# A change to a kernel

A Trainium2 kernel in raw Bass. Each change is traced through the code before it is run; then its result is given, and at the end why.

## The inputs

The reference program's inputs, by name, type and shape:

~~~text
L0_attn_embeddings: float32 [8, 512, 128]
L0_attn_Wq: float32 [16, 128, 8]
L0_attn_bq: float32 [16, 8]
L0_attn_Wk: float32 [16, 128, 8]
L0_attn_bk: float32 [16, 8]
L0_attn_Wv: float32 [16, 128, 8]
L0_attn_bv: float32 [16, 8]
L0_attn_Wo: float32 [128, 128]
L0_attn_bo: float32 [128]
L0_ffn_gate_w: float32 [8, 128]
L0_ffn_gate_b: float32 [8]
L0_ffn_w1: float32 [8, 128, 176]
L0_ffn_b1: float32 [8, 176]
L0_ffn_w3: float32 [8, 128, 176]
L0_ffn_b3: float32 [8, 176]
L0_ffn_w2: float32 [8, 176, 128]
L0_ffn_b2: float32 [8, 128]
L0_ffn_sw1: float32 [128, 176]
L0_ffn_sb1: float32 [176]
L0_ffn_sw3: float32 [128, 176]
L0_ffn_sb3: float32 [176]
L0_ffn_sw2: float32 [176, 128]
L0_ffn_sb2: float32 [128]
L0_c: float32 [8, 128]
L0_wmod: float32 [128, 768]
L1_attn_W_qkv: float32 [128, 384]
L1_attn_b_qkv: float32 [384]
L1_attn_W_proj: float32 [128, 128]
L1_attn_b_proj: float32 [128]
L1_ffn_W_fc: float32 [512, 128]
L1_ffn_W_proj: float32 [128, 512]
L1_c: float32 [8, 128]
L1_wmod: float32 [128, 768]
~~~

## The kernel

This version passes the check below. Parts that the changes do not touch are left out, as marked.

~~~python
from contextlib import ExitStack
import concourse.bass as bass
from concourse import mybir
F32 = mybir.dt.float32
F32R = mybir.dt.float32r
BF16 = mybir.dt.bfloat16
U32 = mybir.dt.uint32
ALU = mybir.AluOpType
ACT = mybir.ActivationFunctionType
AX = mybir.AxisListType
P = 128
NBATCH, SEQ, D = 8, 512, 128
HEADS, DK = 16, 8
TILES = SEQ // P
GROUP = 4
GROUPS = HEADS // GROUP
# ... lines 17 to 23 left out
HPAD = HTILES * P
# ... lines 25 to 43 left out
    at, where = 0, {}
# ... lines 45 to 61 left out
def semaphores(nc, ctx, phase, names):
    return {n: ctx.enter_context(nc.semaphore(f"{phase}_{n}")) for n in names.split()}
# ... lines 64 to 67 left out
def setup_phase(nc, dram, sb):
    x, ident = sb["x"], sb["ident"]
    with ExitStack() as ctx:
        def tile(name, shape, dt=F32):
            return ctx.enter_context(nc.sbuf_tensor(name, shape, dt))
# ... lines 73 to 80 left out
        ps = ctx.enter_context(nc.psum_tensor("setup_ps", [P, 3, 512], F32))
        fb = ctx.enter_context(nc.psum_tensor("setup_front", [P, 4, 512], F32))
        s = semaphores(nc, ctx, "su", "c x0 wmod columns load zero ident tanh sil mm mods scaled chain vp bop")
        front = sb["at"][0]
        s["apart"] = sb["apart"]
        block = ctx.enter_context(nc.Block())
        @block.sync
        def _(sp):
            sp.dma_start(cT[:], dram["c"]).then_inc(s["c"], 16)
            sp.dma_start(x[:, 0:SEQ].rearrange("p (t d) -> p t d", t=TILES),
                         dram["x"][0].rearrange("(t p) d -> p t d", p=P)).then_inc(s["x0"], 16)
            sp.dma_start(wmod[:], dram["wmod"]).then_inc(s["wmod"], 16)
            sp.dma_start(sb["columns"][:], dram["columns"]).then_inc(s["columns"], 16)
            front_rows(sp, dram, sb, 0, 0, front["const"])
            for name in ("maskq", "maskk"):
                sp.dma_start(sb[name][:], dram[name]).then_inc(front["const"], 16)
            sp.dma_start(x[:, SEQ:2 * SEQ].rearrange("p (t d) -> p t d", t=TILES),
                         dram["x"][1].rearrange("(t p) d -> p t d", p=P)).then_inc(sb["x1"], 16)
            sp.dma_start(sb["rows"][:], dram["rows"].partition_broadcast(P)).then_inc(s["load"], 16)
# ... lines 100 to 169 left out
        def _(v):
# ... lines 171 to 209 left out
            v.wait_ge(front["p1"], 1)
            v.tensor_copy(parts["k1"][:], full[:]).then_inc(front["p1"], 1)
            v.wait_ge(front["p1"], 2)
            v.wait_ge(front["p2"], 1)
            v.tensor_tensor(parts["k2"][:], full[:], parts["k1"][:], ALU.subtract).then_inc(front["p2"], 1)
# ... lines 215 to 225 left out
def finish_gather(sp, sb, s, b):
    sp.wait_ge(s["oev"], GROUPS * (b + 1))
    if b > 0:
        sp.wait_ge(s["ctx"], b)
    sp.dma_start(sb["den"][:], sb["Oev"][DENS::VW, :, :]).then_inc(s["compact"], 16)
    sp.dma_start(sb["ctxN"][:], sb["Oev"][0::VW // DK, :, :]).then_inc(s["gath"], 16)
def finish_recip(v, sb, s, b):
    v.wait_ge(s["compact"], 16 * (b + 1))
    if b > 0:
        v.wait_ge(s["rdram"], 16 * b)
    v.reciprocal(sb["rden"][:], sb["den"][:]).then_inc(s["rden"], 1)
def finish_spread(sp, sb, s, b):
    sp.wait_ge(s["rden"], b + 1)
    if b > 0:
        sp.wait_ge(s["dden"], 16 * GROUP * b)
    sp.dma_start(sb["rdram"], sb["rden"][:]).then_inc(s["rdram"], 16)
    sp.wait_ge(s["rdram"], 16 * (b + 1))
    for i in range(GROUP):
        sp.dma_start(sb["denB"][DK * GROUPS * i:DK * GROUPS * (i + 1), :],
                     sb["rdram"][GROUPS * i:GROUPS * (i + 1), :].unsqueeze(0).to_broadcast([DK, GROUPS, SEQ]))\
          .then_inc(s["dden"], 16)
def finish_context(v, sb, s, b):
    v.wait_ge(s["gath"], 16 * (b + 1))
    v.wait_ge(s["dden"], 16 * GROUP * (b + 1))
    v.tensor_tensor(sb["ctxT"][:], sb["ctxN"][:], sb["denB"][:], ALU.mult).then_inc(s["ctx"], 1)
def finish_weights(p, sb, s, layer, b):
    if b > 0:
        p.wait_ge(s["xup"], b)
    gate = sb[f"gateA{layer}"]
    p.tensor_tensor(sb["wog"][:], sb[f"wo{layer}"], gate[:, b, :], ALU.mult).then_inc(s["wog"], 1)
    p.tensor_tensor(sb["brow"][:], sb["bopB"][:, layer, :], gate[:, b, :], ALU.mult).then_inc(s["brow"], 1)
    p.wait_ge(s["brow"], b + 1)
    xb = sb["x"][:, b * SEQ:(b + 1) * SEQ].rearrange("p (t d) -> p t d", t=TILES)
    p.tensor_tensor(xb, xb, both(sb["brow"][:], TILES), ALU.add).then_inc(s["wog"], 1)
def finish_project(pe, sb, s, b, bank):
    pe.wait_ge(s["ctx"], b + 1)
    pe.wait_ge(s["wog"], 2 * (b + 1))
    for t in range(TILES):
        last = pe.matmul(bank[:, t * P:(t + 1) * P], sb["ctxT"][:, t * P:(t + 1) * P], sb["wog"][:],
                         start=True, stop=True)
    return last
def finish_add(v, sb, s, b, bank):
    xb = sb["x"][:, b * SEQ:(b + 1) * SEQ]
    v.tensor_tensor(xb, xb, bank, ALU.add).then_inc(s["xup"], 1)
# ... lines 270 to 314 left out
def front_v(nc, sb, s, n, src):
    nc.scalar.activation(sb["VP"][:, n % 2, :, :, 0::VW // DK], src.rearrange("p (t h d) -> p t h d", t=TILES, h=HEADS),
                         ACT.Copy).then_inc(s["s_read"], 1)
def front_split(p, sb, s, which, n):
# ... lines 319 to 322 left out
    p.tensor_scalar(parts[f"{which}1"][:], full[:], 1.0, 0.0, ALU.mult, ALU.add).then_inc(s["p1"], 1)
    p.wait_ge(s["p1"], k)
    p.tensor_tensor(parts[f"{which}2"][:], full[:], parts[f"{which}1"][:], ALU.subtract).then_inc(s["p2"], 1)
def front_rows(sp, dram, sb, layer, half, sem):
    for r in range(2):
        sp.dma_start(sb["QP"][6 + r::DK, half], dram[f"spareq{layer}"][r]).then_inc(sem, 16)
        sp.dma_start(sb["KP"][6 + r::DK, half], dram[f"sparek{layer}"][r]).then_inc(sem, 16)
def front_stack(sp, sb, s, which, n, read):
    k = 2 * n + (1 + which)
    for part in range(3):
        if part == 0:
            sp.wait_ge(s["s_read"], read)
        elif part == 1:
            sp.wait_ge(s["p1"], k)
        else:
            sp.wait_ge(s["p2"], k)
# ... lines 339 to 342 left out
def lead_scores(pe, sb, s, m, out):
    G, t = divmod(m, 2 * TILES)
# ... lines 345 to 356 left out
def lead_reduce(v, sb, s, m, src):
    G, t = divmod(m, 2 * TILES)
    v.wait_ge(s["m_fill"], m + 1)
    v.tensor_reduce(sb["mx"][:, G % 2, :, t % 2, t // 2], src, AX.X, ALU.max).then_inc(s["m_read"], 1)
def group_shifts(p, sb, s, G, shift):
    top = sb["mx"][:, G % 2].rearrange("p c a t -> p (c a t)")
    nm32, nmx = sb["nm32"], sb["nmx"]
    p.tensor_scalar(nm32[:, G % 2, :], top, -1.0, shift, ALU.mult, ALU.add)
    p.tensor_scalar(nmx[:, G % 2, 0, :], top, -1.0, shift, ALU.mult, ALU.add).then_inc(s["nm0"], 1)
    p.wait_ge(s["nm0"], G + 1)
    p.tensor_tensor(nmx[:, G % 2, 1, :], nm32[:, G % 2, :], nmx[:, G % 2, 0, :], ALU.subtract).then_inc(s["nmx"], 1)
def group_rows(sp, sb, s, G):
    b, g = divmod(G, GROUPS)
# ... lines 370 to 372 left out
def scaled_values(p, sb, s, n, read):
    p.wait_ge(s["s_read"], read)
    cols = sb["VD"][:, n % 2, :, :, 0::VW // DK]
    p.tensor_tensor(cols, sb["VP"][:, n % 2, 0:TILES - 1, :, 0::VW // DK],
                    sb["decay"][:].unsqueeze(1).unsqueeze(3).to_broadcast([P, TILES - 1, HEADS, DK]),
                    ALU.mult).then_inc(s["vd"], 1)
def attention_phase(nc, dram, sb, layer):
    causal = layer == 0
    ph = f"at{layer}"
    VP, Oev = sb["VP"], sb["Oev"]
    QP, KP, idb = sb["QP"], sb["KP"], sb["idb"]
    with ExitStack() as ctx:
        def tile(name, shape, dt=F32):
            return ctx.enter_context(nc.sbuf_tensor(f"{ph}_{name}", shape, dt))
        if causal:
            E0 = tile("E0", [P, 2, GROUP, SEQ])
            E13 = tile("E13", [P, 2, GROUP, SEQ])
            E2 = tile("E2", [P, 2, 2, SEQ])
            maskq, maskk = sb["maskq"], sb["maskk"]
        else:
            E = tile("E", [P, TILES, GROUP, SEQ])
            VD, factor, decay = sb["VD"], sb["factor"], sb["decay"]
        mx, nm32, nmx, nrow = (sb[n] for n in ("mx", "nm32", "nmx", "nrow"))
        def bank(name, n=1):
            return ctx.enter_context(nc.psum_tensor(f"{ph}_{name}", [P, n, 512], F32))
        Mb, Sb, Ob = bank("Mb", 4), bank("Sb", 3), bank("Ob")
        s = sb["attention"] = sb["at"][layer]
        ex, spk = sb["ex"], sb["sp"]
        pk = [s["stackedq"], s["stackedk"]]
        mrow = [s[f"rows{g}"] for g in range(GROUPS)]
        block = ctx.enter_context(nc.Block())
        last_b = NBATCH - 1
        ALLG = NBATCH * GROUPS
        BPG = 6 if causal else 8
        LEAD = 11 if causal else LEAD1
        START = -LEAD if causal else 0
        BPB = BPG * GROUPS
        BEATS = BPB * NBATCH
# ... lines 411 to 416 stand in the diff
                   10: ((2, 256, 512),), 11: ((3, 0, 256),), 12: ((3, 256, 512),)})
        NCH = sum(len(c) for c in CHUNKS.values())
        OEV_AT = max(CHUNKS)
        END = BEATS + OEV_AT - BPG + 1
        NEXT_FILLS = {(6, 16): "eln", (6, 20): "elog", (7, 10): "erw"} if causal else {(6, 20): "sln"}
        EARLY = {-2: "ln", 1: "q", 4: "k"} if causal else {0: "ln", 3: "q", 6: "k"}
        FIRST = 2
        UNITS = 3 if causal else 4
        UNIT_OF = {0: 0, 1: 1, 3: 1, 2: 2} if causal else {0: 0, 1: 1, 2: 2, 3: 3}
        CH_DONE = (2, 4, 5) if causal else (2, 4, 6, 8)
        def slots_S(beat):
            if not 0 <= beat < BEATS:
                return []
            G, t = divmod(beat, BPG)
            if causal and t >= 4:
                return [("exp", G, t, t - 4)]
            return [("exp", G, t, 0), ("exp", G, t, 1)]
        def fills(beat):
            out = []
            if (beat + 4) % BPG == 0 and 0 <= (beat + 4) // BPG < ALLG:
                out.append(("max", (beat + 4) // BPG))
            n, at = divmod(beat, BPB)
            if beat in EARLY:
                out.append((EARLY[beat], 1))
            for name, when, lead in (("ln", LN_AT, 2), ("q", Q_AT, 2), ("k", K_AT, 2), ("v", V_AT, 1)):
                if at == when and (FIRST if lead == 2 else 1) <= n + lead <= last_b:
                    out.append((name, n + lead))
            if (n, at) in NEXT_FILLS:
                out.append((NEXT_FILLS[(n, at)], 0))
            return out
        def chunks(beat):
            return [(beat - off) // BPG for off in CHUNKS if (beat - off) % BPG == 0 and 0 <= (beat - off) // BPG < ALLG], \
                   [off for off in CHUNKS if (beat - off) % BPG == 0 and 0 <= (beat - off) // BPG < ALLG]
        def out_of(beat):
            n, at = divmod(beat, BPB)
            return n - 1 if at == OUT_AT and 1 <= n <= last_b else None
        def m_of(beat):
            m = beat + LEAD
            return divmod(m, BPG) if 0 <= m < BPG * ALLG else None
# ... lines 456 to 458 left out
        if not causal:
            s_slot[("max", 0)] = len(s_slot)
            for m in range(LEAD):
                m_slot[("max",) + divmod(m, BPG)] = m
        for beat in range(START, END):
            for name in slots_S(beat) + fills(beat):
                s_slot[name] = len(s_slot)
            if m_of(beat) is not None:
                m_slot[("max",) + m_of(beat)] = len(m_slot)
            if out_of(beat) is not None:
                m_slot[("out", out_of(beat))] = len(m_slot)
        def done_S(b):
            G = GROUPS * (b + 1) - 1
            return s_slot[("exp", G, BPG - 1, 1)] + 1
        @block.tensor
        def _(pe):
# ... lines 475 to 491 left out
            def max_T(G):
                out = open_S(("max", G))
                pe.wait_ge(s["nmx"], G + 1)
                pe.transpose(out[0:32, 0:P // 2].bitcast(BF16), nmx[:, G % 2].rearrange("p a c -> p (a c)"),
                             idb[:]).then_inc(s["s_fill"], 1)
            def max_score(G, t):
                b, g = divmod(G, GROUPS)
# ... lines 499 to 532 left out
                            last = piece(c, a, qt, a * w, False)
                last.then_inc(s["m_fill"], 1)
            def key_score(G, t, c):
                b, g = divmod(G, GROUPS)
                if t == 0 and c == 0:
                    pe.wait_ge(mrow[g], 32 * (b + 1))
                out = open_S(("exp", G, t, c))
                p0 = ROWS_H * c
                def piece(a, kt, q0, at):
                    return pe.matmul(out[:, at:at + SEQ - q0], KP[p0:p0 + ROWS_H, b % 2, 2 * g + a, kt * P:(kt + 1) * P],
                                     QP[p0:p0 + ROWS_H, b % 2, 2 * g + a, q0:SEQ], start=True, stop=True)
                if not causal:
                    last = piece(t % 2, t // 2, 0, 0)
                elif t < 2:
                    last = piece(t, 0, 0, 0)
                elif t < 4:
                    piece(t - 2, 1, P, 0)
                    last = piece(t - 2, 3, 3 * P, 3 * P)
                else:
                    for a in range(2):
                        last = piece(a, 2, 2 * P, 2 * P * a)
                last.then_inc(s["s_fill"], 1)
            def weights_of(b, G, kt, i, lo):
                h = GROUP * (G % GROUPS) + i
                if not causal and lo >= (kt + 1) * P:
                    return VD[:, b % 2, kt, h, :]
                return VP[:, b % 2, kt, h, :]
            def values(G, off):
                b = G // GROUPS
                for kt, lo, hi in CHUNKS[off]:
# ... lines 563 to 573 stand in the diff
                        for i in range(GROUP):
                            if not causal:
                                moving = E[:, kt, i, q0:q1]
                            elif kt == 0:
                                moving = E0[:, G % 2, i, q0:q1]
                            elif kt == 1:
                                moving = E13[:, G % 2, i, q0 - P:q1 - P]
                            elif kt == 3:
                                moving = E13[:, G % 2, i, q0:q1]
                            else:
                                moving = E2[:, G % 2, i % 2, (i // 2 - 1) * 2 * P + q0:(i // 2 - 1) * 2 * P + q1]
                            last = pe.matmul(Ob[VW * i:VW * (i + 1), 0, q0:q1], weights_of(b, G, kt, i, q0), moving,
                                             start=(kt == 0 and q0 == 0), stop=False, skip_group_check=True)
                    last.then_inc(s["pv"], 1)
            def start_spikes():
                out = open_S(("sln", 0))
                pe.wait_ge(spk["norm"], 1)
                for t in range(TILES):
                    last = pe.transpose(out[:, t * P:(t + 1) * P], sb["xn"][:, t, :], sb["ident"][:])
                last.then_inc(s["s_fill"], 1)
            def start_experts(name):
                out = open_S((name, 0))
                if name == "eln":
                    pe.wait_ge(ex["norm"], 1)
                    for t in range(TILES):
                        last = pe.transpose(out[:, t * P:(t + 1) * P], sb["xn"][:, t, :], sb["ident"][:])
                elif name == "elog":
                    pe.wait_ge(s["s_read"], s_slot[("eln", 0)] + 1)
                    for t in range(TILES):
                        last = pe.matmul(out[:, t * EXPERTS:(t + 1) * EXPERTS], sb["hT"][:, t * P:(t + 1) * P],
                                         sb["gate_w"][:], start=True, stop=True)
                else:
                    pe.wait_ge(ex["ch"], ROUTE_STEPS)
                    for t in range(TILES):
                        last = pe.transpose(out[0:ALL_EXP, t * P:(t + 1) * P], sb["route"]["rw"][:, t, :], sb["ident"][:])
                last.then_inc(s["s_fill"], 1)
            def out_proj(b):
                out = open_M(("out", b))
                finish_project(pe, sb, s, b, out[:, 0, :]).then_inc(s["m_fill"], 1)
# ... lines 613 to 618 stand in the diff
                    values(G, off)
                for name in fills(beat):
                    if name[0] == "max":
                        max_T(name[1])
                    elif name[0] == "ln":
                        norm_T(name[1])
                    elif name[0][0] == "e":
                        start_experts(name[0])
                    elif name[0] == "sln":
# ... lines 628 to 635 stand in the diff
                n = s_slot[name]
                a.wait_ge(s["s_fill"], n + 1)
                return Sb[:, n % 3, :]
            def read_hT(n):
                src = filled(("ln", n))
                front_hT(nc, sb, s, layer, n, src)
            def read_qk(which, n):
                src = filled((which, n))
                if n > 0:
                    a.wait_ge(pk["qk".index(which)], 96 * n)
                front_qk(nc, sb, s, layer, which, src)
            def read_v(n):
                src = filled(("v", n))
                if n >= 2:
                    a.wait_ge(s["pv"], NCH * GROUPS * (n - 1))
                front_v(nc, sb, s, n, src)
            def shift_rows(G):
                src = filled(("max", G))
                if G >= 2:
                    a.wait_ge(mrow[(G - 2) % GROUPS], 32 * ((G - 2) // GROUPS + 1))
                nc.scalar.activation(nrow[:, G % 2, :], src[0:32, 0:P // 2].bitcast(BF16), ACT.Copy)\
                  .then_inc(s["s_read"], 1)
            def exp(G, t, c):
                src = filled(("exp", G, t, c))
                if not causal:
                    kt, a0 = t // 2, t % 2
                    if a0 == 0 and c == 0 and G > 0:
                        a.wait_ge(s["pv"], NCH * (G - 1) + CH_DONE[kt])
                    dst = E[:, kt, 2 * a0 + c, :]
                else:
                    if t % 2 == 0 and c == 0 and G > 1:
                        a.wait_ge(s["pv"], NCH * (G - 2) + CH_DONE[t // 2])
                    dst = (E0[:, G % 2, 2 * t + c, :] if t < 2 else
                           E13[:, G % 2, 2 * (t - 2) + c, :] if t < 4 else E2[:, G % 2, c, :])
                nc.scalar.activation(dst, src, ACT.Exp).then_inc(s["s_read"], 1)
            def start_spikes():
                src = filled(("sln", 0))
                nc.scalar.activation(sb["hT"][:], src, ACT.Identity, bias=sb["mods"][:, 1, 2, 0:1],
                                     scale=sb["mods"][:, 1, 3, 0:1]).then_inc(s["s_read"], 1)
            def start_experts(name):
                src = filled((name, 0))
                if name == "eln":
                    nc.scalar.activation(sb["hT"][:], src, ACT.Identity, bias=sb["mods"][:, 0, 2, 0:1],
                                         scale=sb["mods"][:, 0, 3, 0:1]).then_inc(s["s_read"], 1)
                elif name == "elog":
                    nc.scalar.activation(sb["route"]["raw"][:], src[:, 0:TILES * EXPERTS].rearrange("p (t e) -> p t e", t=TILES),
                                         ACT.Copy).then_inc(s["s_read"], 1)
                else:
# ... lines 684 to 702 stand in the diff
                if causal and divmod(beat, BPB) == (7, 1):
                    route_exp(nc, a, sb, ex, 0)
                for name in fills(beat):
                    if name[0] == "max":
                        shift_rows(name[1])
                    elif name[0] == "ln":
                        read_hT(name[1])
                    elif name[0] == "v":
                        read_v(name[1])
                    elif name[0][0] == "e":
                        start_experts(name[0])
                    elif name[0] == "sln":
                        start_spikes()
                    else:
                        read_qk(*name)
        @block.vector
        def _(v):
            def reduce_max(G, t):
                n = m_slot[("max", G, t)]
                v.wait_ge(s["m_fill"], n + 1)
                if t == 0 and G >= 2:
                    v.wait_ge(s["nmx"], G - 1)
                src = Mb[:, 2 * (n % 2):2 * (n % 2) + 2, :]
                if not causal:
                    v.tensor_reduce(mx[:, G % 2, :, t % 2, t // 2], src, AX.X, ALU.max).then_inc(s["m_read"], 1)
                elif t < 4:
                    qt = 3 - t // 2
                    v.tensor_reduce(mx[:, G % 2, :, t % 2, qt], src[:, :, 0:(qt + 1) * P], AX.X, ALU.max)\
                     .then_inc(s["m_read"], 1)
                else:
# ... lines 733 to 736 left out
            def add_out(b):
# ... lines 738 to 740 left out
                v.wait_ge(s["xup"], b + 1)
                v.sem_inc(s["m_read"], 1)
            for beat in range(START, END):
                if m_of(beat) is not None:
                    reduce_max(*m_of(beat))
                if out_of(beat) is not None:
                    add_out(out_of(beat))
                n, at = divmod(beat, BPB)
# ... lines 749 to 758 left out
                if causal and (n, at) == (4, 3):
                    v.wait_ge(sb["experts_loaded"], 48)
                    v.tensor_scalar(sb["hi"]["w1"][:], sb["w_raw"]["w1"][:], 1.0, None, ALU.mult).then_inc(ex["hi1"], 1)
                if causal and (n, at) == (4, 15):
                    v.wait_ge(ex["hi1"], 1)
                    v.tensor_tensor(sb["lo"]["w1"][:], sb["w_raw"]["w1"][:], sb["hi"]["w1"][:].bitcast(F32), ALU.subtract)\
                     .then_inc(ex["lo1"], 1)
                if causal and (n, at) == (5, 3):
                    v.wait_ge(ex["hi3"], 1)
                    v.tensor_tensor(sb["lo"]["w3"][:], sb["w_raw"]["w3"][:], sb["hi"]["w3"][:].bitcast(F32), ALU.subtract)
# ... lines 769 to 798 left out
        def _(p):
# ... lines 800 to 806 left out
            def shifts(G):
                p.wait_ge(s["m_read"], m_slot[("max", G, BPG - 1)] + 1)
# ... lines 809 to 813 left out
            def diagonal(G, u):
                if not causal:
                    p.wait_ge(s["s_read"], s_slot[("exp", G, 2 * u + 1, 1)] + 1)
                    g = G % GROUPS
                    blocks = E[:, u, :, u * P:(u + 1) * P]
                    p.tensor_tensor(blocks, blocks, factor[:, GROUP * g:GROUP * (g + 1), :], ALU.mult)\
                     .then_inc(s["diag"], 1)
                    return
                p.wait_ge(s["s_read"], s_slot[("exp", G, 2 * u + 1, 1)] + 1)
                if u == 0:
                    diags = (E0[:, G % 2, :, 0:P],)
                elif u == 1:
                    diags = (E13[:, G % 2, :, 0:P], E13[:, G % 2, :, SEQ - P:SEQ])
                else:
                    diags = (E2[:, G % 2].rearrange("p c (a q) -> p (c a) q", a=2)[:, :, 0:P],)
                for blocks in diags:
                    last = p.affine_select(out=blocks, in_=blocks, compare_op=ALU.is_ge, fill=0.0, base=0,
                                           pattern=[[0, GROUP], [1, P]], channel_multiplier=-1)
                last.then_inc(s["diag"], 1)
            for beat in range(START, END + 2):
                if beat >= 2 and (beat - 2) % 2 == 0:
                    G, t = divmod(beat - 2, BPG)
                    if G < ALLG:
                        diagonal(G, t // 2)
                n, at = divmod(beat, BPB)
                G, off = divmod(beat + LEAD - BPG, BPG)
                if off == 0 and 0 <= G < ALLG:
                    shifts(G)
                if causal and beat == -7:
                    front_powers(p, sb, s, 1)
                    normalise(1)
                if EARLY.get(beat) in ("q", "k"):
                    split(EARLY[beat], 1)
                if at == LN_AT - 4 and 2 <= n + 2 <= last_b:
# ... lines 848 to 854 stand in the diff
                if not causal and (n, at) in ((6, 13), (7, 3)):
                    spike_powers(p, sb, spk, n - 6)
                if causal and (n, at) == (6, 6):
                    p.memset(sb["hs"][:, :, 1, :], 0.0).then_inc(ex["zero"], 1)
                if causal and (n, at) == (6, 12):
                    expert_powers(p, sb, ex, 0)
                if causal and (n, at) == (6, 18):
                    p.wait_ge(s["s_read"], s_slot[("eln", 0)] + 1)
# ... lines 863 to 872 stand in the diff
                if n >= 2:
                    sp.wait_ge(s["s_fill"], done_S(n - 2))
                front_stack(sp, sb, s, which, n, s_slot[("qk"[which], n)] + 1)
            def send_rows(G):
                sp.wait_ge(s["s_read"], s_slot[("max", G)] + 1)
                group_rows(sp, sb, s, G)
            if causal:
                front_rows(sp, dram, sb, layer, 1, s["const2"])
                send_rows(0)
                sp.dma_start(sb["x"][:, 2 * SEQ:].rearrange("p (m d) -> p m d", d=D),
                             dram["x"][2:].rearrange("b (t p) d -> p (b t) d", p=P)).then_inc(sb["x_rest"], 16)
            for b in range(NBATCH):
                if b == 0:
                    sp.wait_ge(s["const2"], 64)
                if b == 0:
                    send_rows(1)
                    stack(1, 0)
                    stack(1, 1)
                elif b < last_b:
                    stack(b + 1, 0)
                    send_rows(GROUPS * b + 1)
# ... lines 894 to 902 stand in the diff
                if b > 0:
                    finish_gather(sp, sb, s, b - 1)
                send_rows(GROUPS * b + 2)
                if b == 0 and causal:
                    sp.wait_ge(sb["gates_sent"], 16)
                    sp.dma_start(sb["gates"][:, :, 0:2 * P], sb["gates_dram"][:, 0:2 * P].partition_broadcast(P))\
                      .then_inc(sb["gates_ready"], 16)
                if b == 2 and causal:
                    sp.dma_start(sb["gates"][:, :, 2 * P:4 * P], sb["gates_dram"][:, 2 * P:4 * P].partition_broadcast(P))\
                      .then_inc(sb["gates_late"], 16)
                if b > 0:
                    finish_spread(sp, sb, s, b - 1)
                send_rows(GROUPS * b + 3)
                if b < last_b:
                    send_rows(GROUPS * b + 4)
            if causal:
                sp.wait_ge(s["s_read"], s_slot[("erw", 0)] + 1)
                sp.dma_start(sb["rw_dram"][0], sb["hs"][RW_AT:RW_AT + EXPERTS, 0, 1, :]).then_inc(ex["rwd"], 16)
def expert_stats(v, sb, s, bn):
    r = sb["route"]
    for t in range(TILES):
        last = v.bn_stats(r["st"][:, t, :], sb["x"][:, bn * SEQ + t * P:bn * SEQ + (t + 1) * P])
    last.then_inc(s["stats"], 1)
    v.wait_ge(s["stats"], 2 * bn + 1)
    for t in range(TILES):
        last = v.bn_aggr(r["mv"][:, t, :], r["st"][:, t, :])
    last.then_inc(s["stats"], 1)
    v.wait_ge(s["stats"], 2 * bn + 2)
    v.tensor_scalar(r["ve"][:], r["mv"][:, :, 1], EPS, None, ALU.add).then_inc(s["veps"], 1)
def expert_powers(p, sb, s, bn):
# ... lines 933 to 982 left out
def expert_phase(nc, dram, sb):
    x, ident, gate, mods = sb["x"], sb["ident"], sb["gateB0"], sb["mods"]
    gate_w, b1, b3 = (sb[n] for n in ("gate_w", "b1", "b3"))
    with ExitStack() as ctx:
        def tile(name, shape, dt=F32):
            return ctx.enter_context(nc.sbuf_tensor(f"ex_{name}", shape, dt))
        hi, lo, w2, hs, rw = sb["hi"], sb["lo"], sb["w2"], sb["hs"], sb["route"]["rw"]
# ... lines 990 to 999 left out
        def bank(name, n=1):
            return ctx.enter_context(nc.psum_tensor(f"ex_{name}", [P, n, 512], F32))
        Ab, Bb, Fb, Yb, Tb = bank("Ab", 2), bank("Bb", 2), bank("Fb", 2), bank("Yb"), bank("Tb")
        s = sb["ex"]
        at = sb["attention"]
        nx = sb["at"][1]
        block = ctx.enter_context(nc.Block())
        N = HTILES
        last_b = NBATCH - 1
# ... lines 1009 to 1015 left out
        def _(sp):
# ... lines 1017 to 1021 left out
            def spread_weights(bn, half, tiles):
                sp.wait_ge(s["rwd"], 16 * (bn + 1))
                for j in tiles:
# ... lines 1025 to 1027 left out
                    for e, p0, p1 in experts_of(j):
                        sp.dma_start(R[p0:p1, r % RING, :], sb["rw_dram"][half, e:e + 1, :].partition_broadcast(p1 - p0))\
# ... lines 1030 to 1034 left out
            front_rows(sp, dram, sb, 1, 0, nx["const"])
            front_rows(sp, dram, sb, 1, 1, nx["const2"])
            spread_weights(0, 0, range(RING, ROUTED))
            sp.dma_start(sb["decay"][:], dram["decay"]).then_inc(nx["table"], 16)
            sp.dma_start(sb["factor"][:], dram["alibi"]).then_inc(nx["table"], 16)
# ... lines 1040 to 1048 left out
        def _(p):
# ... lines 1050 to 1054 left out
            def update_x(b):
                xb = x[:, bass.ds(b * SEQ, SEQ)]
                wait_apart(s, p, s["t1"], b + 1)
                p.tensor_tensor(xb, xb, t1[:], ALU.add).then_inc(s["xup"], 1)
            def body(b, half):
# ... lines 1060 to 1067 left out
                if b == 1:
                    p.memset(sb["VD"][:], 0.0).then_inc(nx["vdz"], 1)
                if b == 2:
                    p.wait_ge(nx["table"], 32)
                    p.wait_ge(nx["vdz"], 1)
# ... lines 1073 to 1091 left out
        def _(a):
# ... lines 1093 to 1100 left out
            def read_rw(bn, half):
# ... lines 1102 to 1105 left out
                nc.scalar.activation(hs[RW_AT:RW_AT + ALL_EXP, half, 1, :], Tb[0:ALL_EXP, 0, :], ACT.Copy)\
# ... lines 1107 to 1115 left out
            def silu(b, j, n):
                q = (13 * (n % 2) + j) % 2
                a.wait_ge(s["z"], N * b + (j + 1))
                if j < SHARED:
# ... lines 1120 to 1122 left out
                    dst, src = hs[0:rows, n % 2, j, :], z[0:rows, q, :]
                else:
# ... lines 1125 to 1127 left out
                    dst, src = th[:, r % 2, :], z[:, q, :]
                nc.scalar.activation(dst, src, ACT.Silu).then_inc(s["th"], 1)
# ... lines 1130 to 1138 left out
            def shift_rows():
                a.wait_ge(nx["s_fill"], 5)
                nc.scalar.activation(sb["nrow"][:, 0, :], Tb[0:32, 0, 0:P // 2].bitcast(BF16), ACT.Copy)\
# ... lines 1142 to 1161 left out
        def _(v):
# ... lines 1163 to 1180 left out
            def gated(b):
                v.wait_ge(s["y"], b + 1)
                if not is_int(b, 0):
                    v.wait_ge(s["xup"], b)
# ... lines 1185 to 1187 left out
            def body(b, half):
                for j in range(N):
# ... lines 1190 to 1199 left out
                    if b in (FRONT_AT - 1, last_b) and j == 4:
                        n = int(b == last_b)
                        v.wait_ge(s["xup"], n + 1)
                        front_stats(v, sb, nx, n)
                        front_aggregate(v, sb, nx, n)
                    if not is_int(b, last_b):
                        if j == 0:
                            if b + 1 == last_b:
                                v.wait_ge(at["xup"], NBATCH)
# ... lines 1209 to 1228 left out
        def _(pe):
# ... lines 1230 to 1249 left out
            def up(b, j, half):
# ... lines 1251 to 1256 left out
                for bankk, w in ((Ab, "w1"), (Bb, "w3")):
                    pe.matmul(bankk[:, q, :], hi[w][:, cols], h_hi[half][:], start=True, stop=False)
                    pe.matmul(bankk[:, q, :], hi[w][:, cols], h_lo[half][:], start=False, stop=False)
                    last = pe.matmul(bankk[:, q, :], lo[w][:, cols], h_hi[half][:], start=False, stop=True)
                last.then_inc(s["up"], 1)
            def down(b, j, half):
# ... lines 1263 to 1273 left out
                for t in range(TILES):
                    last = pe.matmul(Yb[:, 0, t * P:(t + 1) * P], hidden[:, t * P:(t + 1) * P], w2[:, j, :],
# ... lines 1276 to 1280 left out
            def body(b, half):
                for j in range(N):
# ... lines 1283 to 1289 left out
                    if b == FRONT_AT and j in (1, 3, 5, 7):
                        step = j // 2
                        if step == 0:
                            pe.wait_ge(at["xup"], NBATCH)
# ... lines 1294 to 1302 left out
                    if b == last_b and j == 8:
                        pe.wait_ge(s["free"], 3 * NBATCH)
                        pe.wait_ge(nx["nmx"], 1)
                        pe.transpose(Tb[0:32, 0, 0:P // 2].bitcast(BF16), sb["nmx"][:, 0].rearrange("p a c -> p (a c)"),
# ... lines 1307 to 1338 left out
def spike_phase(nc, dram, sb, out):
# ... lines 1340 to 1342 left out
    last_b = NBATCH - 1
    with ExitStack() as ctx:
        def tile(name, shape, dt=F32):
            return ctx.enter_context(nc.sbuf_tensor(f"sp_{name}", shape, dt))
# ... lines 1347 to 1351 left out
        def bank(name, n=1):
            return ctx.enter_context(nc.psum_tensor(f"sp_{name}", [P, n, 512], F32))
# ... lines 1354 to 1356 left out
        at = sb["attention"]
        block = ctx.enter_context(nc.Block())
        @block.gpsimd
        def _(p):
            def gated(b):
                p.wait_ge(s["lvl"], STEPS * (b + 1))
                if b > 0:
                    p.wait_ge(s["xup"], b)
# ... lines 1365 to 1369 left out
                p.tensor_tensor(xb, xb, t1[:], ALU.add).then_inc(s["xup"], 1)
# ... lines 1371 to 1378 left out
        def _(sp):
            finish_gather(sp, sb, at, last_b)
            finish_spread(sp, sb, at, last_b)
            for b in range(NBATCH):
                sp.wait_ge(s["xup"], b + 1)
# ... lines 1384 to 1449 left out
        def _(v):
# ... lines 1451 to 1460 left out
            for b in range(NBATCH + 1):
# ... lines 1462 to 1470 left out
                if b == 2:
                    v.wait_ge(s["proj"], 1)
                    finish_add(v, sb, at, last_b, Pb[:, 0, :])
                    v.wait_ge(at["xup"], NBATCH)
# ... lines 1475 to 1477 left out
def build(nc, dram, out):
    with ExitStack() as ctx:
        sb = {}
        def tile(name, shape, dt=F32):
            sb[name] = ctx.enter_context(nc.sbuf_tensor(name, shape, dt))
        tile("x", [P, NBATCH * SEQ])
        tile("ident", [P, P])
        tile("mhalf", [P, TILES])
        tile("mods", [P, 2, 4, NBATCH])
        tile("Oev", [P, GROUPS, SEQ])
        tile("ctxN", [P, SEQ])
        tile("den", [P, SEQ // 8])
        tile("rden", [P, SEQ // 8])
        tile("denB", [P, SEQ])
        tile("ctxT", [P, SEQ])
        tile("VP", [P, 2, TILES, HEADS, VW])
        tile("wog", [P, P])
        tile("brow", [P, P])
        tile("bopB", [P, 2, P])
        tile("bop", [1, 2, P])
        tile("QP", [P, 2, HEADS // 2, SEQ], BF16)
        tile("KP", [P, 2, HEADS // 2, SEQ], BF16)
        tile("idb", [P, P], BF16)
        tile("maskq", [P, P], BF16)
        tile("maskk", [P, P], BF16)
        tile("mx", [P, 2, 2, 2, TILES])
        tile("nm32", [P, 2, GROUP * TILES])
        tile("nmx", [P, 2, 2, GROUP * TILES], BF16)
        tile("nrow", [2 * GROUP * TILES, 2, P], BF16)
        tile("xn", [P, TILES, P])
        tile("hT", [P, SEQ])
        tile("st", [P, TILES, 6])
        tile("mv", [P, TILES, 2])
        for name in ("ve", "nmean", "rstd"):
            tile(name, [P, TILES])
        sb["parts"] = {n: ctx.enter_context(nc.sbuf_tensor(n, [P, SEQ], BF16)) for n in ("q0", "q1", "q2", "k0", "k1", "k2")}
# ... lines 1514 to 1520 stand in the diff
        sb["rdram"] = nc.dram_tensor("rdram", (HEADS, SEQ), F32, kind="Internal").ap()
        sb["keep"] = ctx
        tile("gate_rows", [NBATCH, 4 * P])
        tile("gates", [P, NBATCH, 4 * P])
        tile("columns", [P, COLUMNS["end"]])
        tile("rows", [P, ROWS["end"]])
        for layer in range(2):
            for i, n in enumerate("AB"):
                k = 2 * layer + i
                sb[f"gate{n}{layer}"] = sb["gates"][:, :, k * P:(k + 1) * P]
        for whole, parts in (("columns", COLUMNS), ("rows", ROWS)):
            names = list(parts)
            for n, after in zip(names, names[1:]):
                sb[n] = sb[whole][:, parts[n]:parts[after]]
        for n in ("x1", "x_rest", "gates_late", "gates_sent", "gates_ready", "stored", "apart"):
            sb[n] = ctx.enter_context(nc.semaphore(n))
        sb["sp"] = semaphores(nc, ctx, "sp", "load stats veps rstd norm fill hT up relu sq down lvl gate proj t1 xup")
        setup_phase(nc, dram, sb)
        with ExitStack() as expert_ctx:
            def expert_tile(name, shape, dt=F32):
                return expert_ctx.enter_context(nc.sbuf_tensor(f"ex_{name}", shape, dt))
            sb["ex"] = semaphores(nc, expert_ctx, "ex", "loaded zero hi1 lo1 hi3 stats veps rstd norm fill free hT hhi "
                                  "hlo proj ch exp rwT rwd up u3 z th hh down y t1 xup")
            sb["experts_loaded"] = sb["ex"]["loaded"]
            sb["spread"] = semaphores(nc, expert_ctx, "ex_spread", " ".join(str(c) for c in range(RING)))
            sb["rw_dram"] = nc.dram_tensor("rw_dram", (2, EXPERTS, SEQ), F32, kind="Internal").ap()
            for n in ("hi", "lo"):
                sb[n] = {w: expert_tile(f"{w}_{n}", [P, HPAD], F32R) for w in ("w1", "w3")}
            sb["w2"] = expert_tile("w2", [P, HTILES, D])
# ... lines 1550 to 1557 left out
            with ExitStack() as raw_ctx:
                sb["w_raw"] = {n: raw_ctx.enter_context(nc.sbuf_tensor(f"{n}_raw", [P, HPAD], F32)) for n in ("w1", "w3")}
                attention_phase(nc, dram, sb, 0)
            for name, shape in (("factor", [P, HEADS, P]), ("decay", [P, HEADS]),
                                ("VD", [P, 2, TILES - 1, HEADS, VW])):
                sb[name] = ctx.enter_context(nc.sbuf_tensor(name, shape, F32, side="right"))
            expert_phase(nc, dram, sb)
        tile("wfc", [P, FFN])
        tile("wproj", [P, FFN // P, P])
        attention_phase(nc, dram, sb, 1)
        spike_phase(nc, dram, sb, out)
# ... lines 1569 to 1593 left out
def constants(np):
# ... lines 1595 to 1601 left out
    for layer in range(2):
# ... lines 1603 to 1605 left out
        if layer == 1:
            for kt in range(TILES - 1):
                for part in range(3):
                    r, d = spare[3 * kt + part]
                    q[r, :, d] = si[part][kt].reshape(HEADS // 2, 2, SEQ).transpose(1, 0, 2)
                    k[r, :, d] = inside[kt].astype("bfloat16")
# ... lines 1612 to 1622 left out
def layout(np, i):
# ... lines 1624 to 1628 left out
    def by_strip(w):
        return w.reshape(GROUPS, GROUP, DK, D).transpose(1, 2, 0, 3).reshape(D, D)
    def by_strip_rows(v):
        return v.reshape(GROUPS, GROUP, DK).transpose(1, 2, 0).reshape(D, 1)
# ... lines 1633 to 1654 left out
    w2 = np.zeros((HPAD, D), np.float32)
    w2[0:HID] = np.asarray(i["L0_ffn_sw2"])
    w2[P + RW_AT:P + RW_AT + EXPERTS] = np.asarray(i["L0_ffn_b2"])
    w2[P + RW_AT + EXPERTS] = np.asarray(i["L0_ffn_sb2"])
    w2[SHARED * P:] = np.asarray(i["L0_ffn_w2"]).reshape(-1, D)
    d["w2"] = f(w2.reshape(HTILES, P, D).transpose(1, 0, 2))
# ... lines 1661 to 1666 left out
def kernel(**inputs):
# ... lines 1668 to 1672 left out
    dram = {n: nc.dram_tensor(f"in_{n}", a.shape, mybir.dt.from_np(a.dtype), kind="ExternalInput").ap()
            for n, a in arrays.items()}
    out = nc.dram_tensor("out", (NBATCH, SEQ, D), F32, kind="ExternalOutput").ap()
    build(nc, dram, out)
    r = run_bass_kernel_spmd(nc, [{f"in_{n}": a for n, a in arrays.items()}], core_ids=[0])
    return r.results[0]["out"]
~~~

## The check

Each version is built for the chip and then run in the instruction-level simulator with its race detector on. The run must end, and the outputs must be finite and agree with the reference within bounds. A version can fail by a data race, a semaphore race, a deadlock, NaN or inf, wrong values, a read of memory that it has not written, or a refusal by the build. The simulator fills memory that was never written with NaN and refuses most reads of bytes that still belong to an earlier tile. The race detector takes semaphore waits and drains, with what follows from them, as order. Queue order serves between TensorE's matmuls and transposes, except in the row-tile case below; on another engine it does not order a compute instruction's write after an earlier compute instruction's read, whatever the distance. It also counts as data races, when nothing orders them, two engines on one PSUM bank and 32-partition quadrant, reads included; two matmuls from different row tiles of one tiling mode into one bank and quadrant; and two Pool instructions in which different Q7 cores both read or both write the same 16 partitions, the cores being counted from each operand's start partition. A wait on an engine's compute instruction covers its earlier compute instructions. Most reads of SBUF or PSUM bytes last written under another tensor's name are refused, padding included.

## Change 1, to the kernel above

~~~diff
--- before.py
+++ after.py
@@ -411,6 +411,7 @@
         SHIFT = 0.0 if causal else ALIBI_SHIFT
         LN_AT, Q_AT, K_AT, V_AT, RECIP_AT, CTX_AT, OUT_AT = (
             (14, 17, 20, 6, 9, 17, 19) if causal else (24, 26, 28, 8, 10, 20, 22))
+        WEIGHTS_AT = BPB + 2 if causal else OUT_AT + 3
         CHUNKS = ({5: ((0, 0, 256),), 6: ((0, 256, 512),), 7: ((1, 128, 512),), 8: ((3, 384, 512),), 9: ((2, 256, 512),)}
                   if causal else
                   {6: ((0, 0, 256), (0, 256, 512)), 7: ((1, 0, 256),), 8: ((1, 256, 512),), 9: ((2, 0, 256),),
@@ -563,11 +564,13 @@
                     pe.wait_ge(s["diag"], UNITS * G + UNIT_OF[kt] + 1)
                     if kt == 0 and lo == 0:
                         if G > 0:
-                            pe.wait_ge(s["oev"], G)
+                            pe.wait_ge(s["oevl" if causal else "oev"], G)
                         if G % GROUPS == 0:
                             pe.wait_ge(s["s_read"], s_slot[("v", b)] + 1)
                             if not causal:
                                 pe.wait_ge(s["vd"], b + 1)
+                    if causal and kt == 0 and lo > 0 and G > 0:
+                        pe.wait_ge(s["oev"], G)
                     cut = (kt + 1) * P
                     spans = [(lo, cut), (cut, hi)] if not causal and lo < cut < hi else [(lo, hi)]
                     for q0, q1 in spans:
@@ -613,6 +616,8 @@
             for beat in range(START, END):
                 if m_of(beat) is not None:
                     max_score(*m_of(beat))
+                if out_of(beat) is not None:
+                    out_proj(out_of(beat))
                 for _, G, t, c in slots_S(beat):
                     key_score(G, t, c)
                 for G, off in zip(*chunks(beat)):
@@ -628,8 +633,6 @@
                         start_spikes()
                     else:
                         project(*name)
-                if out_of(beat) is not None:
-                    out_proj(out_of(beat))
         @block.scalar
         def _(a):
             def filled(name):
@@ -684,19 +687,32 @@
                     a.wait_ge(ex["zero"], 1)
                     nc.scalar.activation(sb["hs"][RW_AT:RW_AT + ALL_EXP, 0, 1, :], src[0:ALL_EXP, :], ACT.Copy)\
                       .then_inc(s["s_read"], 1)
+            def read_O_left(G):
+                b, g = divmod(G, GROUPS)
+                a.wait_ge(s["pv"], NCH * G + 3)
+                if g == 0 and b > 0:
+                    a.wait_ge(s["gath"], 16 * b)
+                    a.wait_ge(s["compact"], 16 * b)
+                nc.scalar.activation(Oev[:, g, 0:2 * P], Ob[:, 0, 0:2 * P], ACT.Copy).then_inc(s["oevl"], 1)
             def read_O(G):
                 b, g = divmod(G, GROUPS)
                 a.wait_ge(s["pv"], NCH * (G + 1))
                 if g == 0 and b > 0:
                     a.wait_ge(s["gath"], 16 * b)
                     a.wait_ge(s["compact"], 16 * b)
-                nc.scalar.activation(Oev[:, g, :], Ob[:, 0, :], ACT.Copy).then_inc(s["oev"], 1)
+                lo = 2 * P if causal else 0
+                nc.scalar.activation(Oev[:, g, lo:SEQ], Ob[:, 0, lo:SEQ], ACT.Copy).then_inc(s["oev"], 1)
             for beat in range(START, END):
                 for _, G, t, c in slots_S(beat):
                     exp(G, t, c)
                 G, off = divmod(beat - OEV_AT, BPG)
+                if causal and off == BPG - 1 and 0 <= G + 1 < ALLG:
+                    read_O_left(G + 1)
                 if off == 0 and 0 <= G < ALLG:
                     read_O(G)
+                if causal and beat % BPB == 12 and 1 <= beat // BPB <= 3:
+                    w, src = ((sb["w_raw"]["w1"], "w1"), (sb["w_raw"]["w3"], "w3"), (sb["w2"], "w2"))[beat // BPB - 1]
+                    a.dma_start(w[:], dram[src]).then_inc(sb["experts_loaded"], 16)
                 if causal and divmod(beat, BPB) == (4, 12):
                     a.wait_ge(sb["experts_loaded"], 48)
                     nc.scalar.activation(sb["hi"]["w3"][:], sb["w_raw"]["w3"][:], ACT.Copy).then_inc(ex["hi3"], 1)
@@ -848,7 +864,7 @@
                     front_powers(p, sb, s, n + 2)
                 if at == LN_AT - 3 and 2 <= n + 2 <= last_b:
                     normalise(n + 2)
-                if at == Q_AT + 1 and FIRST <= n + 2 <= last_b:
+                if at == Q_AT + (2 if causal else 1) and FIRST <= n + 2 <= last_b:
                     split("q", n + 2)
                 if at == K_AT + 1 and FIRST <= n + 2 <= last_b:
                     split("k", n + 2)
@@ -863,10 +879,10 @@
                     expert_split(p, sb, ex, 0, sb["h_hi0"][:], sb["h_lo0"][:])
                 if not causal and at == V_AT + 1 and 1 <= n + 1 <= last_b:
                     decayed(n + 1)
-                if at == OUT_AT + 3 and 0 <= n <= last_b:
-                    if n == 0:
+                if at == WEIGHTS_AT % BPB and 0 <= n - WEIGHTS_AT // BPB <= last_b:
+                    if n == WEIGHTS_AT // BPB:
                         p.wait_ge(sb["gates_ready" if causal else "gates_late"], 16)
-                    finish_weights(p, sb, s, layer, n)
+                    finish_weights(p, sb, s, layer, n - WEIGHTS_AT // BPB)
         @block.sync
         def _(sp):
             def stack(n, which):
@@ -894,9 +910,6 @@
                     stack(b + 1, 1)
                 else:
                     send_rows(GROUPS * b + 1)
-                if 1 <= b <= 3 and causal:
-                    dst, src = ((sb["w_raw"]["w1"], "w1"), (sb["w_raw"]["w3"], "w3"), (sb["w2"], "w2"))[b - 1]
-                    sp.dma_start(dst[:], dram[src]).then_inc(sb["experts_loaded"], 16)
                 if b == 0 and not causal:
                     for name in ("wfc", "wproj"):
                         sp.dma_start(sb[name][:], dram[name]).then_inc(spk["load"], 16)
@@ -1514,7 +1527,7 @@
         sb["full"] = {n: ctx.enter_context(nc.sbuf_tensor(f"full_{n}", [P, SEQ], F32)) for n in "qk"}
         sb["at"] = [semaphores(
             nc, ctx, f"at{layer}", "const const2 table veps rstd norm s_fill s_read m_fill m_read stackedq stackedk "
-            "rows0 rows1 rows2 rows3 r p1 p2 nm0 nmx diag vd vdz pv oev compact gath rden rdram dden ctx wog brow xup")
+            "rows0 rows1 rows2 rows3 r p1 p2 nm0 nmx diag vd vdz pv oevl oev compact gath rden rdram dden ctx wog brow xup")
             for layer in range(2)]
         tile("ones", [1, P])
         sb["gates_dram"] = nc.dram_tensor("gates_dram", (NBATCH, 4 * P), F32, kind="Internal").ap()
~~~

### Trace

1. The hunks, in order.
 - Hunk 1 defines `WEIGHTS_AT`: 24 + 2 = 26 in layer 0, 22 + 3 = 25 in layer 1.
 - Hunk 2 alters `values`: in layer 0 the chunk `(0, 0, 256)` waits on the new `oevl`, and `(0, 256, 512)` waits on `oev`. The PSUM tensor is `Ob`.
 - Hunks 3 and 4 move `out_proj` on the PE from the end of a beat to just after `max_score`. The bank is an `Mb` slot.
 - Hunk 5 adds `read_O_left` on ScalarE (`Ob[:, 0, 0:256]` to `Oev[:, g, 0:256]`, semaphore `oevl`) and cuts `read_O` to columns 256 to 512, both in layer 0 only. It also adds three weight loads on the ScalarE queue.
 - Hunk 6 moves the layer 0 q split from beat 18 of a batch to beat 19.
 - Hunk 7 moves `finish_weights` to `WEIGHTS_AT`.
 - Hunk 8 removes the weight loads from the SP queue.
 - Hunk 9 adds the `oevl` name to both layers.

2. Constants for layer 0: `BPG` = 6, `BPB` = 24, `LEAD` = 11, `START` = -11, `BEATS` = 192, `CHUNKS` keys 5 to 9, so `NCH` = 5, `OEV_AT` = 9 and `END` = 192 + 9 - 6 + 1 = 196. Chunks of group G run at beats 6G+5 to 6G+9. The next group starts at 6G+11, so chunks of two groups never interleave and `pv` counts in order.

3. Does `NCH * G + 3` cover the whole left half? Chunk 5 writes 0 to 256, chunk 6 writes 256 to 512, and chunk 7 (`kt` 1) writes 128 to 512. Chunk 8 writes 384 to 512 and chunk 9 writes 256 to 512. After the third `pv` nothing more lands in columns 0 to 256, so the values of the left half are final. That closes the value question.

4. When is the new read issued? `off == BPG - 1` with `G, off = divmod(beat - 9, 6)` gives beat 6G'+8 for `read_O_left(G')`. First trip: G' = 0 at beat 8, with wait `pv >= 3`. Middle, G' = 16: beat 104, wait `pv >= 83`. Last, G' = 31: beat 194, wait `pv >= 158`; `read_O(31)` is at beat 195, inside `END` = 196. All 32 left reads are therefore issued, and `oevl` reaches 32.

5. What does the PE do next to that read? `bank("Ob")` has n = 1, so `Ob` is one 512-column fp32 bank. Halves of columns are not separate banks. Chunk 8 writes `Ob[VW * i:VW * (i + 1), 0, 384:512]` for four strips, and `read_O_left` reads `Ob[:, 0, 0:2 * P]` on all 128 partitions. The footprints share bank and quadrants. The Trainium skill's PSUM page says that TensorE writing while ScalarE reads one bank and quadrant collides even at disjoint columns.

6. Is chunk 8 of group 0 held until the read is over? Its only wait in `values` is `pe.wait_ge(s["diag"], UNITS * G + UNIT_OF[kt] + 1)` with `UNIT_OF[3]` = 1: `diag >= 2`, the same value that chunk 7 had already waited for. The `oevl` and `oev` waits are both under `kt == 0`. Nothing in chunk 8 or chunk 9 waits on `oevl`.

7. Could an indirect wait order them? At beat 8 the PE does the max score, then `key_score(1, 2, 0)` and `key_score(1, 2, 1)`, then chunk 8. ScalarE at beat 8 does `exp` for those two slots, each waiting for that `s_fill`, and only then `read_O_left(0)`. Hence the read follows the PE's key scores, and no PE instruction ahead of chunk 8 can wait on a ScalarE instruction behind that read without a cycle. The other way round, the read waits `pv >= 3` and `s_fill` values from before chunk 8, whose own increment would be the fourth `pv`. Neither direction has an edge. Chunk 8 of group 0 and `read_O_left(0)` are concurrent, and the same holds for every G. Chunk 9 at beat 9 follows key scores that need `s_read` of slots three back, so it may be unordered too.

8. Second boundary: chunk 5 of group G waits `oevl >= G` only, while `read_O(G-1)` reads columns 256 to 512 at beat 6G+3. Chunk 5 at beat 6G+5 is preceded by the key score of t = 5. With a three-slot `Sb` (`n % 3`) and no fill between, slot n-3 is `("exp", G, 3, 0)`, which ScalarE runs before `read_O(G-1)`; its `s_read` does not cover that read. The `diag` wait depends on `exp(G, 1, 1)`, earlier still. The lines of `open_S` are left out, so the exact wait value is not visible, but this pair is a second suspect of the same kind.

9. Accumulation bits: does chunk 5's `start` at `q0 == 0` destroy the unread right half? It clears bits, not data, and chunk 6 waits `oev >= G` before overwriting columns 256 to 512. No value fault there.

10. `out_proj` moved: `m_slot` still numbers `m_of` before `out_of` in a beat, matching the PE. Its `wog >= 2(b+1)` comes from `finish_weights(b)` at beat 24(b+1)+2, and `out_proj(b)` sits at 24(b+1)+19. Its `ctx` comes from the vector engine, whose inputs are copies of `oev >= 4(b+1)` groups, read by beat 24(b+1)+3. No cycle is visible.

11. `finish_weights(7)` runs at beat 194, and the Pool loop ends at `END + 2` = 198. For b = 0 it is at beat 26, with the `gates_ready` wait kept by `n == WEIGHTS_AT // BPB` = 1. Layer 1 keeps beat 25 of the same batch, as before. The `xup >= b` wait refers to `add_out(b-1)` at 24b+19, earlier. Closed.

12. The weight loads move to beats 36, 60 and 84 on ScalarE, each adding 16; the consumers wait for the full 48 at (4, 3) = beat 99 and (4, 12). The destinations are the same tensors, owned since before the block. ScalarE is a legal HWDGE issuer. Closed. The q split at 19 still precedes the k split at 21; the body of its wait is left out.

13. `oevl` adds two semaphores; the printed lists come to under the 256 on the core, of which some are reserved. Likely no refusal follows.

14. Ranking: the build and the first beats show no fault. At beat 8 of layer 0 the ScalarE read of `Ob` and the PE's chunk 8 write share one bank and all four quadrants with no edge either way. This is certain for a detector that works from ordering. Step 8's pair comes later. The forecast is a PSUM bank conflict, reported as a data race.

Verdict before the run: it fails with a data race (chance of passing: 4 in 100).

### Result

The version failed with a data race.

~~~text
PsumBankConflict: PSUM bank conflict (core 0): Activation READ(at0_Ob) and the earlier PE WRITE(at0_Ob) both use PSUM bank 7, partitions 0-31, and nothing orders them: the earlier instruction is PE instruction #167 and engine Activation is only synchronized with PE instructions through #166.
Prior Instruction I-436 :  PE Matmult wait:S[at0_diag]>=2 out=[dt.float32@at0_Ob_set+384:[[512, 32], [1, 128]]] in=[dt.float32@at0_E13_set+384:[[4096, 128], [1, 128]], dt.float32@VP_set+1536:[[4096, 128], [1, 32]]] start_tensor_calc=False stop_tensor_calc=False tile_size=(128, 32) tile_position=(0, 0) 
Current Instruction I-3418 : ACT Activation wait:S[at0_pv]>=3 out=[dt.float32@Oev_set:[[2048, 128], [1, 256]]] in=[dt.float32@at0_Ob_set:[[512, 128], [1, 256]], 0, 1, 0] func=ActivationFunctionType.Copy  update:S[at0_oevl]++1
~~~

## Trying a fix

Steps 5 to 7 found it: PE #167, chunk 8 waiting only `at0_diag` >= 2, against the Activation read waiting `at0_pv` >= 3, bank 7. Chunk 8 must wait for `oevl`. Step 8's printed twin, chunk 5 against `read_O`, needs `oev`; with one bank, no column split replaces these waits.

~~~diff
--- before.py
+++ after.py
@@ -565,11 +565,11 @@
                     if kt == 0 and lo == 0:
                         if G > 0:
-                            pe.wait_ge(s["oevl" if causal else "oev"], G)
+                            pe.wait_ge(s["oev"], G)
                         if G % GROUPS == 0:
                             pe.wait_ge(s["s_read"], s_slot[("v", b)] + 1)
                             if not causal:
                                 pe.wait_ge(s["vd"], b + 1)
-                    if causal and kt == 0 and lo > 0 and G > 0:
-                        pe.wait_ge(s["oev"], G)
+                    if causal and kt == 3:
+                        pe.wait_ge(s["oevl"], G + 1)
                     cut = (kt + 1) * P
                     spans = [(lo, cut), (cut, hi)] if not causal and lo < cut < hi else [(lo, hi)]
~~~

`oevl` >= G + 1 holds chunks 8 and 9 behind the left read, and `oev` >= G holds chunk 5 behind both reads. The new risk is a cycle, but the left read at beat 6G+8 needs only key scores and chunks that PE issues before chunk 8, besides a gather of the previous batch. The moved `out_proj` and `finish_weights` could still hide a second fault in left-out lines, which seems unlikely. Chance of passing: 85 in 100.

The patched version passed the check.

The run confirms the two waits together, not each alone; the patched version was not run on a chip. It cures the fault, keeps the early left read and gives up its overlap with chunk 8, and chunk 5's overlap with `read_O`. The forecast's "needs only key scores and chunks" is false: queued before the read, `shift_rows` also waits, from G = 2 on, on `mrow`, which SP's transfers raise. That the moved parts were unlikely to fail was partly a guess at left-out lines.

## Why change 1 failed

The deciding rule is bank and 32-partition quadrant, not columns. It comes from the check, the message and the Trainium skill's PSUM page.

In the first kernel, `read_O` waited `NCH * (G + 1)` before it read the whole bank, and chunk `(0, 0, 256)` waited `oev`.

A chip would be harmed where the accesses overlap: that page gives an error and mostly wrong colliding reads, disjoint columns included.

The trace in hindsight. The forecast was right, by the reported pair. Steps 5 to 7 decide it and hold.

Step 7's doubt about chunk 9 was not tested alone; in the patched version chunk 9 follows chunk 8's wait on `oevl`. Step 8's second pair was not reported. It rested on the left-out `open_S`, and the patched version closes it, whatever those lines hold, since chunk 5 there waits `oev >= G`. Step 12 left the split's body open; the patched version passed with the q split at beat 19.

To carry over. When a PSUM evacuation is split by columns so that one engine reads part of a bank early, check that every access by another engine to the same bank and 32-partition quadrant is ordered with the read, even where the columns are disjoint.
